# A change to a kernel

A Trainium2 kernel in raw Bass. Each change is traced through the code before it is run; then its result is given, and at the end why.

## The inputs

From the reference program:

~~~python
kernel_name = 'mk_recurrent_d1_jaxref_r4_f56dfe'
_drawn_inputs = setup_inputs
def setup_inputs(seed: int=0):
    np.random.seed(seed)
    _w = jnp.asarray
    def _L0_attn_setup():
        import jax, jax.numpy as jnp
        import numpy as np
        HEADS = 16
        key = jax.random.key(seed)
        ks = jax.random.split(key, 5)
        B, T, D = (2, 512, 512)
        s = 0.02
        return {'x': jax.random.normal(ks[0], (B, T, D), dtype=jnp.float32), 'Wq': jax.random.normal(ks[1], (D, D), dtype=jnp.float32) * s, 'Wk': jax.random.normal(ks[2], (D, D), dtype=jnp.float32) * s, 'Wv': jax.random.normal(ks[3], (D, D), dtype=jnp.float32) * s, 'Wo': jax.random.normal(ks[4], (D, D), dtype=jnp.float32) * s}
    _L0_attn_in = _L0_attn_setup()
    def _L0_ffn_setup():
        import jax, jax.numpy as jnp
        import numpy as np
        LN_EPS = 1e-05
        Q_EPS = 1e-05
        def ternary_quantize(w):
            scale = jnp.mean(jnp.abs(w))
            return jnp.clip(jnp.round(w / (scale + Q_EPS)), -1.0, 1.0)
        def layernorm(x, gamma, beta):
            mu = jnp.mean(x, axis=-1, keepdims=True)
            var = jnp.mean(jnp.square(x - mu), axis=-1, keepdims=True)
            return (x - mu) * jax.lax.rsqrt(var + LN_EPS) * gamma + beta
        key = jax.random.key(seed)
        k_x, k_w = jax.random.split(key)
        B, S, D_IN, D_OUT = (4, 512, 512, 512)
        x = jax.random.normal(k_x, (B, S, D_IN), dtype=jnp.float32)
        std = np.sqrt(2.0 / D_OUT).astype(np.float32)
        weight = jax.random.normal(k_w, (D_OUT, D_IN), dtype=jnp.float32) * std
        bias = jnp.zeros((D_OUT,), dtype=jnp.float32)
        ln_gamma = jnp.ones((D_IN,), dtype=jnp.float32)
        ln_beta = jnp.zeros((D_IN,), dtype=jnp.float32)
        return {'x': x, 'weight': weight, 'bias': bias, 'ln_gamma': ln_gamma, 'ln_beta': ln_beta}
    _L0_ffn_in = _L0_ffn_setup()
    _d = {'L0_attn_x': _L0_attn_in['x'], 'L0_attn_Wq': _L0_attn_in['Wq'], 'L0_attn_Wk': _L0_attn_in['Wk'], 'L0_attn_Wv': _L0_attn_in['Wv'], 'L0_attn_Wo': _L0_attn_in['Wo'], 'L0_ffn_weight': _L0_ffn_in['weight'], 'L0_ffn_bias': _L0_ffn_in['bias'], 'L0_ffn_ln_gamma': _L0_ffn_in['ln_gamma'], 'L0_ffn_ln_beta': _L0_ffn_in['ln_beta']}
    _x0 = _d['L0_attn_x']
    _d['L0_attn_x'] = jax.random.normal(jax.random.fold_in(jax.random.key(seed), 1), (2, 2048, 512), dtype=_x0.dtype)
    del _x0
    return _d
def setup_inputs(seed=0):
    import zlib
    import numpy as np
    out = dict(_drawn_inputs(seed))
    spreads = {'L0_ffn_bias': (0.0, 0.8), 'L0_ffn_ln_gamma': (1.0, 0.6), 'L0_ffn_ln_beta': (0.0, 0.8)}
    factors = {'L0_attn_Wq': 8.0, 'L0_attn_Wk': 8.0}
    for name, (base, spread) in spreads.items():
        noise = np.random.default_rng([zlib.crc32(name.encode()), seed]).standard_normal(out[name].shape)
        drawn = base * np.exp(spread * noise) if base else spread * noise
        out[name] = jnp.asarray(drawn.astype(out[name].dtype))
    for name, factor in factors.items():
        out[name] = (out[name] * factor).astype(out[name].dtype)
    return out
~~~

## The kernel

This version passes the check below. Parts that the changes do not touch are left out, as marked.

~~~python
from contextlib import ExitStack
import concourse.bass as bass
from concourse import mybir
F32 = mybir.dt.float32
F32R = mybir.dt.float32r
BF16 = mybir.dt.bfloat16
F16 = mybir.dt.float16
ACT = mybir.ActivationFunctionType
ALU = mybir.AluOpType
AX = mybir.AxisListType
P = 128
B, T, D, H = 2, 2048, 512, 16
DH = D // H
KT = D // P
HQ = P // DH
NQ = H // HQ
NQUAD = B * NQ
CW = 512
NCH = T // CW
CT = CW // P
NT = T // P
SCALE = float(T) ** -0.5
# ... lines 23 to 26 left out
NSTEP = sum(CT * c + CT for c in range(NCH))
STEPS = [(c, j) for c in range(NCH) for j in range(CT * c + CT)]
NPAIR = HQ // 2
START = 8
GROUPS = STEPS[::2]
NG = len(GROUPS)
FIRST = [GROUPS.index((c, 0)) for c in range(NCH)]
# ... lines 34 to 38 left out
def max_banks():
    banks = []
    for h in range(HQ):
        for i in range(NT):
            for f in range((i + 1) // CT):
                banks.append(([(h, i, f * CW, CW)], slice(h, h + 1), slice(i * MXC + f, i * MXC + f + 1)))
    for i in range(NT):
        w = (i + 1) % CT * P
        if w:
            slot = i * MXC + (i + 1) // CT
            heads = max(1, CW // w)
            for h in range(0, HQ, heads):
                banks.append(([(h + x, i, (i + 1) // CT * CW, w) for x in range(heads)], slice(h, h + heads), slice(slot, slot + 1)))
    return banks
def diagonal(seg):
    h, tile, k0, w = seg
    return k0 + w == (tile + 1) * P
def quarter_of(bank):
    return bank[0][0][1] // CT
MAXB = sorted(max_banks(), key=quarter_of)
NMB = len(MAXB)
ENDS = [sum(quarter_of(bank) <= q for bank in MAXB) for q in range(NCH)]
NLOW = ENDS[1]
def width(s):
    c, j = STEPS[s]
    return CW - max(0, j - CT * c) * P
def on_diagonal(s):
    c, j = STEPS[s]
    return j >= CT * c
def diagonals_before(s):
    return sum(on_diagonal(i) for i in range(s))
def summed(gr, last):
    c, j = GROUPS[gr]
    return not (last and c > 0 and j >= CT * c)
def summed_before(gr, last):
    return sum(summed(g, last) for g in range(gr))
# ... lines 75 to 84 stand in the diff
        order.append(("bank", q, k))
        if k + 1 in ENDS:
            due.append((len(order) + TURN_LAG, q, ENDS.index(k + 1)))
        if due and len(order) >= due[0][0]:
            order.append(("turn", *due.pop(0)[1:]))
    return order + [("turn", *d[1:]) for d in due]
def max_entries():
    early = max_order([(0, k) for k in range(NLOW)])
    pieces = [(0, 0, FIRST_STEPS, [(0, k) for k in range(NLOW, ENDS[2])]), (0, FIRST_STEPS, OWN_STEPS, [(0, k) for k in range(ENDS[2], NMB)])]
    for qn in range(NQUAD):
        if qn:
            pieces.append((qn, 0, OWN_STEPS, [(qn, k) for k in range(UPFRONT, NMB)]))
        pieces.append((qn, OWN_STEPS, NSTEP, [(qn + 1, k) for k in range(UPFRONT) if qn + 1 < NQUAD]))
    order = max_order([bank for piece in pieces for bank in piece[3]])
    shares, start = {}, 0
    for z, (qn, first, end, banks) in enumerate(pieces):
        upto = order.index(("bank", *banks[-1])) + 1 if banks else len(order)
# ... lines 102 to 111 stand in the diff
    return early + order, len(early), shares
ENTRIES, NEARLY, SHARES = max_entries()
def max_bank(n):
    return 1 + n % 2 if n < NEARLY else n % NBS
def used_before(n):
    held = [m for m in range(max(0, n - 2 * NBS), n) if max_bank(m) == max_bank(n)]
    return held[-1] if held else None
def banks_upto(n):
    return sum(e[0] == "bank" for e in ENTRIES[:n + 1])
def turns_upto(n):
    return sum(e[0] == "turn" for e in ENTRIES[:n + 1])
# ... lines 123 to 135 left out
def build(nc, x, Wq, Wk, Wv, Wo, Wf, bias, gamma, beta, out):
    top = ExitStack()
    with top:
# ... lines 139 to 144 left out
        q_hi = nc.dram_tensor("q_hi", [B * D, T], F32).ap()
        q_lo = nc.dram_tensor("q_lo", [B * D, T], F32).ap()
        k_hi = nc.dram_tensor("k_hi", [B * D, T], F32).ap()
        k_lo = nc.dram_tensor("k_lo", [B * D, T], F32).ap()
        v_quad = nc.dram_tensor("v_quad", [NQUAD * P, NT * P], F32).ap()
        v_cum = nc.dram_tensor("v_cum", [B * D, T], F32).ap()
        m_rows = nc.dram_tensor("m_rows", [NQUAD * NCH * HQ, CW], F32).ap()
        gate = nc.dram_tensor("gate", [B * T, D], F32).ap()
        num_t = nc.dram_tensor("num_t", [B * D, T], F32).ap()
        l_rows = nc.dram_tensor("l_rows", [B * H, T], F32).ap()
        r_rows = nc.dram_tensor("r_rows", [B * H, T], F32).ap()
# ... lines 156 to 161 left out
        ahead = sbuf(pa, "ahead", [P, 2 * P + 1], F32)
# ... lines 163 to 168 left out
        xh.append(sbuf(pa, "xh1", [P, KT, CW], F32R))
        xl.append(sbuf(pa, "xl1", [P, KT, CW], F32R))
# ... lines 171 to 197 left out
        acc = [[sbuf(pc, f"acc{i}_{p}", [P, 2, CW], F32) for p in range(NPAIR)] for i in range(2)]
        cum = [sbuf(pc, f"cum{i}", [P, CW], F32) for i in range(2)]
        E = [sbuf(pc, f"E{i}", [P, CW], F32) for i in range(2)]
        later = sbuf(pc, "later", [P, CW], F16)
        tot = sbuf(pc, "tot", [P, 1], F32)
        halves = [sbuf(pc, f"half{i}", [P, HQ, T // 2], F32R) for i in range(2)]
        Vs = [sbuf(pc, f"Vs{i}", [P, NT, P], F32) for i in range(2)]
        halves += [sbuf(pc, f"half{i}", [P, HQ, T // 2], F32R) for i in range(2, 8)]
# ... lines 206 to 218 left out
        gr = [sbuf(pd, f"gr{i}", [P, CT, D], F32) for i in range(2)]
# ... lines 220 to 222 left out
        lr = sbuf(pd, "lr", [P, H * T // P], F32)
# ... lines 224 to 227 left out
        at_half.append(sbuf(pd, "at_values", [P, 15 * 2 * P], F32))
# ... lines 229 to 232 left out
        at_half.append(sbuf(pd, "at_other", [P, 9 * 2 * P], F32))
# ... lines 234 to 253 left out
        P_full = sem("P_full")
# ... lines 255 to 260 left out
        xl_done = sem("xl_done")
# ... lines 262 to 265 left out
        yh_done = sem("yh_done")
# ... lines 267 to 270 left out
        vs_done = sem("vs_done")
# ... lines 272 to 284 left out
        cum_in = [sem(f"cum_in{i}") for i in range(2)]
        tot_in = sem("tot_in")
# ... lines 287 to 292 left out
        e_in = [sem(f"e_in{i}") for i in range(2)]
        S_full = sem("S_full")
        exp_done = sem("exp_done")
        pool_waited = sem("pool_waited")
# ... lines 297 to 300 left out
        later_done = sem("later_done")
        sum_done = sem("sum_done")
        L_full = sem("L_full")
        E_done = sem("E_done")
        sub_done = sem("sub_done")
        SE_done = sem("SE_done")
        NE_done = sem("NE_done")
# ... lines 308 to 331 left out
        AT_GATE, AT_KEYS, AT_VALUES, NPU = NQ, NQ + CT, 2 * NQ + CT, 2 * NQ + 2 * CT
        NCHUNK = B * NCH
        last_step = [STEPS.index((c, CT * c + CT - 1)) for c in range(NCH)]
        credited = [mrow_done, P_full, yl_done, V_full, vs_out, gs_done, cs_done, zb_done, carry_done, ost_done, lst_done, L_full, pv_done, sum_done, sel_done, later_done, SE_done, NE_done, exp_done, mx_done, sub_done, oo_done, sg_done, E_done,
                    *st_out, *gs_out, *cs_out, *ost_out, *lst_out, *oo_out, mul_done, al_done, D_full]
        block = top.enter_context(nc.Block())
        def phase_a_over(eng):
            for s in range(4):
                eng.wait_ge(st_out[s], START + NCHUNK * 2 * 32)
            eng.wait_ge(vs_out, START + NCHUNK * NQ * 16)
            for m in range(NQ):
                eng.wait_ge(cs_out[m], START + NCHUNK * 16)
            for s in range(2):
                eng.wait_ge(gs_out[s], START + NCHUNK * (CT // 2) * 16)
            eng.wait_ge(carry_done, START + NCHUNK * NQ)
            eng.wait_ge(T_full, KT + NCHUNK * KT)
            eng.wait_ge(V_full, START + NCHUNK * NQ)
            eng.wait_ge(P_full, START + NCHUNK * NPU)
        def attention_over(eng):
            for s in range(2):
                eng.wait_ge(ost_out[s], START + NQUAD * NCH // 2 * 16)
                eng.wait_ge(lst_out[s], START + NQUAD * NCH // 2 * 16)
            eng.wait_ge(L_full, START + NQUAD * NCH)
            eng.wait_ge(NE_done, START + NQUAD * NCH)
            eng.wait_ge(ost_done, START + NQUAD * NCH)
        def quads(body):
            for qn in range(NQUAD):
                body(qn, qn % 2, qn < NQUAD - 1, qn > 0)
        def numerators(b, c):
            return num_t[bass.ds(b * D, D), c * CW:(c + 1) * CW].rearrange("(k p) w -> p k w", p=P)
        all_banks = [bank[:] for bank in psM] + [bank[:] for bank in psS]
        WIDE = STEPS.index((3, 0)) * HQ
        def score_bank(n, last):
            return all_banks[(n - WIDE) % len(all_banks)] if last and n >= WIDE else psS[n % NBS][:]
        def weights(s, h):
            c, j = STEPS[s]
# ... lines 368 to 376 left out
        def chunks(body):
            for n in range(NCHUNK):
                body(n, n % NCH, n + 1 < NCHUNK)
        @block.sync
        def _(sp):
# ... lines 382 to 389 left out
            sp.dma_start(bias_b[:], bias.rearrange("(u n) -> u n", u=1).broadcast_to([P, D])).then_inc(bias_in, 16)
# ... lines 391 to 396 left out
            def load_half(qn, par, half):
                cols = slice(half * T // 2, (half + 1) * T // 2)
                def heads(a):
                    return a[bass.ds(qn * P, P), cols].rearrange("(h d) t -> d h t", d=DH)
                into = (kq_low, kq_high)[half][par]
                for g, (qa, ka) in enumerate(((q_hi, k_hi), (q_lo, k_hi), (q_hi, k_lo))):
                    rows = slice(g * DH, (g + 1) * DH)
                    sp.dma_start(Qs[par][half][rows].bitcast(F32), heads(qa)).then_inc(into, 16)
                    sp.dma_start(Ks[par][half][rows].bitcast(F32), heads(ka)).then_inc(into, 16)
            def load_ones(par, half):
                sp.dma_start(Ks[par][half][MROW:MROW + 1].bitcast(F32).rearrange("o h t -> o (h t)"),
                             ones[0:HQ * T // 2 // P, :]).then_inc(ones_in[par][half], 16)
            def load_values(qn, par):
                sp.dma_start(Vs[par][:], v_quad[bass.ds(qn * P, P), :].rearrange("p (j n) -> p j n", n=P)).then_inc(v_in[par], 16)
# ... lines 411 to 417 left out
            def load_chunk(m, c):
                i, cols = c % 2, slice(c * CW, (c + 1) * CW)
                sp.wait_ge(ost_out[i], START + (m * (NCH // 2) + c // 2) * 16)
                sp.dma_start(cum[i][:], v_cum[bass.ds(m * P, P), cols]).then_inc(cum_in[i], 16)
                if c == 0:
                    sp.wait_ge(sub_done, START + m * NCH)
                    sp.dma_start(tot[:], v_cum[bass.ds(m * P, P), T - 1:T],
                                 allow_slow_non_contiguous=True).then_inc(tot_in, 16)
                sp.wait_ge(lst_out[i], START + (m * (NCH // 2) + c // 2) * 16)
                sp.wait_ge(m0_out[c], (m + 1) * 16)
                for h in range(HQ):
                    sp.dma_start(E[i][h * DH:(h + 1) * DH, :],
                                 m_rows[bass.ds((NCH * m + c) * HQ + h, 1), :].broadcast_to([DH, CW])).then_inc(e_in[i], 16)
            def chunk(n, c, ahead):
# ... lines 432 to 437 left out
                    sp.wait_ge(lo_done, n * 2 * NQ + k + 1)
                    sp.dma_start(lo[rows, cols], st_lo[k % 4][:].bitcast(F32)).then_inc(st_out[k % 4], 16)
                for k in range(NQ):
                    store_parts(k)
                if n + 2 < NCHUNK:
                    load_x(n + 2)
# ... lines 444 to 449 stand in the diff
                    for k in range(4):
                        sp.wait_ge(st_out[k], START + 2 * 2 * 32)
                    sp.wait_ge(whi_done, 3)
                    sp.wait_ge(wlo_done, 3)
                    load_half(0, 0, 0)
                    load_ones(0, 0)
                if n == NCHUNK - 3:
# ... lines 457 to 467 stand in the diff
                    sp.dma_start(v_quad[bass.ds(b * D + m * P, P), cols].rearrange("p (j n) -> p j n", n=P),
                                 vs[:, :, m * P:(m + 1) * P]).then_inc(vs_out, 16)
                for m in range(NQ):
                    sp.wait_ge(cs_done, START + n * NQ + m + 1)
                    sp.dma_start(v_cum[bass.ds(b * D + m * P, P), cols], cs[m][:]).then_inc(cs_out[m], 16)
            chunks(chunk)
            phase_a_over(sp)
            def store_chunk(qn, c):
                i, cols = c % 2, slice(c * CW, (c + 1) * CW)
                sp.wait_ge(ost_done, START + qn * NCH + c + 1).then_inc(sp_waited, 1)
                sp.dma_start(num_t[bass.ds(qn * P, P), cols], cum[i][:]).then_inc(ost_out[i], 16)
                sp.wait_ge(lst_done, START + qn * NCH + c + 1).then_inc(sp_waited, 1)
                sp.dma_start(l_rows[bass.ds(qn * HQ, HQ), cols], E[i][::DH, :]).then_inc(lst_out[i], 16)
            for half in range(2):
                load_half(1, 1, half)
                load_ones(1, half)
            load_values(1, 1)
            def denominators(b):
                sp.dma_start(lr[:], l_rows[bass.ds(b * H, H), :].rearrange("r (a w) -> (r a) w", w=H * T // P)).then_inc(lr_in, 16)
            def reciprocals(b):
                sp.wait_ge(lrec_done, b + 1)
                sp.dma_start(r_rows[bass.ds(b * H, H), :].rearrange("r (a w) -> (r a) w", w=H * T // P), lr[:]).then_inc(r_out, 16)
                sp.wait_ge(r_out, (b + 1) * 16)
            def spread(b, c):
                for k in range(KT):
                    for h in range(HQ):
                        sp.dma_start(rb[c][h * DH:(h + 1) * DH, k, :],
                                     r_rows[bass.ds(b * H + k * HQ + h, 1), c * CW:(c + 1) * CW].broadcast_to([DH, CW])).then_inc(r_in[c], 16)
            def quad(qn, par, more, follows):
                if not more:
                    sp.wait_ge(pv_done, START + (NQUAD - 1) * NSTEP)
# ... lines 499 to 502 left out
                if follows:
                    store_chunk(qn - 1, NCH - 1)
                    load_chunk(qn, 1)
                    if more:
                        sp.wait_ge(pv_done, START + qn * NSTEP)
                        load_half(qn + 1, 1 - par, 1)
                        load_values(qn + 1, 1 - par)
                store_chunk(qn, 0)
# ... lines 511 to 517 stand in the diff
                store_chunk(qn, 1)
                store_maxima(qn, 3)
# ... lines 520 to 532 stand in the diff
                    sp.wait_ge(pv_done, START + qn * NSTEP + STEPS.index((NCH - 1, NT // 2)))
                    load_half(qn + 2, par, 0)
            quads(quad)
            store_chunk(NQUAD - 1, NCH - 1)
            attention_over(sp)
            sp.dma_start(ac[2][:], numerators(0, 2)).then_inc(ac_in[2], 16)
            spread(0, 2)
            def batch(b, more):
                if more:
                    denominators(b + 1)
                for c in range(NCH):
                    n = b * NCH + c
                    if c == 0:
                        sp.wait_ge(mul_done, START + n * KT)
                        spread(b, NCH - 1)
                        if more:
                            reciprocals(b + 1)
                    if more and c < NCH - 1:
                        sp.wait_ge(mul_done, START + (n + 1) * KT)
                        spread(b + 1, c)
# ... lines 553 to 555 left out
            for s in range(2):
                sp.wait_ge(oo_out[s], START + NCHUNK // 2 * 16)
        @block.gpsimd
        def _(pool):
# ... lines 560 to 564 left out
            g.affine_select(out=ident[:], in_=ones[:], compare_op=ALU.is_equal, fill=0.0, base=0,
                            pattern=[[1, P]], channel_multiplier=-1).then_inc(const_a, 1)
            pool.wait_ge(const_a, 4)
            def powers(n):
                for i, to in enumerate((rstd, r2[n % 2])):
                    pool.wait_ge(ve_done, 2 * n + i + 1)
                    g.tensor_tensor(to[:], ve[i][:], mhalf[:], ALU.pow).then_inc(rstd_done, 1)
# ... lines 572 to 585 left out
            g.affine_select(out=negm[:], in_=negm[:], compare_op=ALU.is_ge, fill=-BIG, base=CW - P,
                            pattern=[[-1, CW]], channel_multiplier=1).then_inc(const_c, 1)
            pool.wait_ge(const_c, 3)
            masks_none = mx[:].rearrange("p (h t) c -> p h t c", h=HQ)[:, :, NT - 1, CT]
            g.affine_select(out=masks_none, in_=masks_none, compare_op=ALU.is_gt, fill=-BIG, base=P - 1,
                            pattern=[[0, HQ]], channel_multiplier=-1).then_inc(const_c, 1)
            for n in range(2, NCHUNK):
                powers(n)
            def quad(qn, par, more, follows):
                exps = qn * NSTEP * HQ
                def select(s):
                    c, j = STEPS[s]
                    o = (j - CT * c) * P
                    for p in range(NPAIR):
                        pool.wait_ge(exp_done, START + exps + s * HQ + 2 * p + 2).then_inc(pool_waited, 1)
                        tile = (Pb[s % RING][:, 2 * p:2 * p + 2] if j else acc[c % 2][p])[:, :, o:o + P]
                        g.affine_select(out=tile, in_=tile, compare_op=ALU.is_ge, fill=0.0, base=0,
                                        pattern=[[0, 2], [1, P]], channel_multiplier=-1).then_inc(sel_done, 1)
                def add(gr):
                    c, j = GROUPS[gr]
                    s = 2 * gr + 1
                    o = max(0, j + 1 - CT * c) * P
                    if j == 0:
                        pool.wait_ge(pv_done, START + qn * NSTEP + s)
                    for p in range(NPAIR):
                        heads, to = slice(2 * p, 2 * p + 2), acc[c % 2][p]
                        if on_diagonal(s):
                            pool.wait_ge(sel_done, START + (qn * NDIAG + diagonals_before(s)) * NPAIR + p + 1).then_inc(pool_waited, 1)
                        else:
                            pool.wait_ge(exp_done, START + exps + s * HQ + 2 * p + 2)
# ... lines 616 to 621 stand in the diff
                        select(s)
                        select(s + 1)
                        if j > CT * c and summed(gr, not more):
                            add(gr - 1)
# ... lines 626 to 642 stand in the diff
                    pool.wait_ge(ac_in[c], (b + 1) * 16)
                    pool.wait_ge(r_in[c], (b + 1) * H * 16)
                    for k in range(KT):
                        g.tensor_tensor(ac[c][:, k, :], ac[c][:, k, :], rb[c][:, k, :], ALU.mult).then_inc(mul_done, 1)
        @block.scalar
        def _(act):
            a = nc.scalar
# ... lines 650 to 655 left out
            def y_high(m, k):
                a.activation(yh[:, k, :], turn_bank(m, k)[:], ACT.Identity, bias=zeros[:, 0:1], scale=gam[:, k:k + 1]).then_inc(yh_done, 1)
# ... lines 658 to 662 left out
            for k in range(KT):
                act.wait_ge(xl_done, k + 1)
# ... lines 665 to 667 left out
            for k in range(KT):
                a.activation(xh[1][:, k, 0:P], zeros[:, 0:P], ACT.Identity, bias=bet[:, k:k + 1], scale=1.0).then_inc(bet_done, 1)
# ... lines 670 to 681 left out
            def chunk(n, c, ahead):
                def high(k):
                    act.wait_ge(P_full, START + n * NPU + (k if k < NQ else AT_KEYS + k - NQ) + 1)
# ... lines 685 to 694 left out
                for k in range(KT):
                    high(NQ + k)
                    max_rows(early_share(n, early_slot("keys", k)))
                    if ahead:
# ... lines 699 to 702 left out
                for j in range(CT):
                    act.wait_ge(P_full, START + n * NPU + AT_VALUES + j + 1)
                    a.copy(vs[:, j, :], psP[j % 4][:]).then_inc(vs_done, 1)
            chunks(chunk)
            def exps(qn, s, last=False):
                c, j = STEPS[s]
# ... lines 709 to 711 left out
                else:
                    act.wait_ge(pv_done, START + qn * NSTEP + s - RING + 1)
                    if s % 2:
                        act.wait_ge(sum_done, START + (qn * NG + summed_before(max(0, s // 2 - 1), last) - (s < 2)) * NPAIR)
                for h in range(HQ):
                    act.wait_ge(S_full, (qn * NSTEP + s) * HQ + h + 1)
                    a.activation(weights(s, h)[:, o:], score_bank(s * HQ + h, last)[:, o:], ACT.Exp, scale=SCALE).then_inc(exp_done, 1)
# ... lines 719 to 735 stand in the diff
                        exps(qn + 1, 0)
            quads(quad)
            def high(n, c):
                act.wait_ge(D_full, START + (n - 1) * CT)
                for k in range(KT):
                    act.wait_ge(mul_done, START + n * KT + k + 1)
                    a.copy(ah[c % 2][:, k, :], ac[c][:, k, :]).then_inc(ah_done, 1)
            def load_xg(n, c):
                act.dma_start(xr[c % 2][:], x_v[n]).then_inc(xg_in[c % 2], 16)
                act.dma_start(gr[c % 2][:], gate_v[n]).then_inc(xg_in[c % 2], 16)
# ... lines 746 to 748 left out
            def batch(b, more):
                for c in range(NCH):
                    n = b * NCH + c
                    follows = more or c < NCH - 1
# ... lines 753 to 757 left out
                    if more and c < NCH - 1:
# ... lines 759 to 765 left out
        def _(dve):
# ... lines 767 to 777 left out
            def normal(n):
# ... lines 779 to 781 left out
                for j in range(CT):
                    ins = v.tensor_scalar(xn[:, j, :], xt[:, j, :], mv[:, j, 0:1], rstd[:, j:j + 1], ALU.subtract, ALU.mult)
                ins.then_inc(xt_used, 1)
                v.tensor_tensor(vr[:], mv[:, :, 1], rstd[:], ALU.mult).then_inc(vr_done, 1)
                dve.wait_ge(vr_done, 2 * n + 1)
                v.tensor_tensor(vr[:], vr[:], rstd[:], ALU.mult).then_inc(vr_done, 1)
                dve.wait_ge(vr_done, 2 * n + 2)
                v.tensor_scalar(ve[1][:], vr[:], EPS, None, ALU.add).then_inc(ve_done, 1)
            def x_low(m, k):
                dve.wait_ge(yh_done if m else xh_done, m * KT + k + 1)
                v.tensor_tensor(xl[m % 2][:, k, :], turn_bank(m, k)[:], xh[m % 2][:, k, :].bitcast(F32), ALU.subtract).then_inc(xl_done, 1)
            def y_low(m, k):
                dve.wait_ge(yh_done, m * KT + k + 1)
                v.scalar_tensor_tensor(out=yl[:, k, :], in0=turn_bank(m, k)[:], scalar=gam[:, k:k + 1], in1=yh[:, k, :].bitcast(F32),
                                       op0=ALU.mult, op1=ALU.subtract).then_inc(yl_done, 1)
# ... lines 797 to 805 left out
            v.tensor_scalar(wsc[:, 0:1], psW[:, 0:1], 1.0 / (D * D), EPS, ALU.mult, ALU.add).then_inc(wprep, 1)
            dve.wait_ge(wprep, 1)
            v.tensor_scalar(wsc[:, 1:2], wsc[:, 0:1], 0.5, None, ALU.mult).then_inc(wprep, 1)
            v.tensor_scalar(wsc[:, 2:3], wsc[:, 0:1], -0.5, None, ALU.mult).then_inc(wprep, 1)
# ... lines 810 to 816 left out
            for k in range(KT):
                dve.wait_ge(bet_done, k + 1)
                v.scalar_tensor_tensor(out=xl[1][:, k, 0:P], in0=ones[:], scalar=bet[:, k:k + 1], in1=xh[1][:, k, 0:P].bitcast(F32),
                                       op0=ALU.mult, op1=ALU.subtract).then_inc(betl_done, 1)
            def maxima(entries):
                flat = mx[:].rearrange("p (h t) c -> p h (t c)", h=HQ)
                for n in entries:
                    kind, m, *rest = ENTRIES[n]
                    if kind == "bank":
                        segs, heads, slots = MAXB[rest[0]]
                        w, ns, nh = segs[0][3], len(segs), heads.stop - heads.start
                        dve.wait_ge(M_full, n + 1)
                        bank = all_banks[max_bank(n)]
                        if diagonal(segs[0]):
                            for z, (h, tile, k0, _) in enumerate(segs):
                                part = bank[:, z * w:(z + 1) * w]
                                slot = tile * MXC + k0 // CW
                                ins = v.tensor_tensor_reduce(out=part, in0=part, in1=negm[:, CW - w:], scale=1.0, scalar=-3e38,
                                                             op0=ALU.add, op1=ALU.max, accum_out=flat[:, h, slot:slot + 1])
                        else:
                            ins = v.tensor_reduce(flat[:, heads, slots], bank[:, 0:ns * w].rearrange("p (a b c) -> p a b c", a=nh, c=w),
# ... lines 838 to 841 left out
            def row_maxima(m, c):
                dve.wait_ge(mx_done, START + m * NMB + ENDS[c])
# ... lines 844 to 847 left out
            def chunk(n, c, ahead):
                def low(k):
                    dve.wait_ge(hi_done, n * 2 * NQ + k + 1)
                    v.tensor_tensor(st_lo[k % 4][:], psP[k % 4][:], st_hi[k % 4][:].bitcast(F32), ALU.subtract).then_inc(lo_done, 1)
                if n == EARLY_CHUNKS[0]:
                    dve.wait_ge(const_c, FOR_MAXIMA)
# ... lines 854 to 859 stand in the diff
                low(2)
                maxima(early_share(n, early_slot("queries", 2)))
                low(3)
                maxima(early_share(n, early_slot("queries", 3)))
                if n == 0:
                    dve.wait_ge(B_full, 1)
# ... lines 866 to 868 left out
                for j in range(CT):
                    dve.wait_ge(P_full, START + n * NPU + AT_GATE + j + 1)
                    dve.wait_ge(gs_done, START + n * CT + max(0, j - 1))
                    v.scalar_tensor_tensor(out=zb[j % 2][:], in0=psP[j % 4][:], scalar=r2[n % 2][:, j:j + 1], in1=bias_b[:],
                                           op0=ALU.mult, op1=ALU.add).then_inc(zb_done, 1)
                    maxima(early_share(n, early_slot("gate", j)))
                for k in range(KT):
                    low(NQ + k)
                    maxima(early_share(n, early_slot("keys", k)))
# ... lines 878 to 883 stand in the diff
                    dve.wait_ge(carry_done, START + n * NQ)
                    v.tensor_tensor_scan(cs[m][:], psT[m][:], zeros[:], 0.0 if c == 0 else carry[:, m:m + 1],
                                         ALU.add, ALU.add).then_inc(cs_done, 1)
                for m in range(NQ):
# ... lines 888 to 893 stand in the diff
            def numerators(qn, c):
                i, k = c % 2, qn * NCH + c
                dve.wait_ge(pv_done, START + qn * NSTEP + last_step[c] + 1)
                dve.wait_ge(SE_done, START + k + 1)
                v.tensor_tensor(cum[i][:], psO[:], cum[i][:], ALU.add).then_inc(ost_done, 1)
            def denominators(qn, c):
                i, k = c % 2, qn * NCH + c
                dve.wait_ge(L_full, START + k + 1)
                dve.wait_ge(NE_done, START + k + 1)
                v.tensor_tensor(E[i][:], psL[:], E[i][:], ALU.add).then_inc(lst_done, 1)
            def quad(qn, par, more, follows):
                for gr, (c, j) in enumerate(GROUPS):
                    if j == 0 and (c > 0 or follows):
                        numerators(*((qn, c - 1) if c else (qn - 1, NCH - 1)))
                    for s in (2 * gr, 2 * gr + 1):
                        for h in range(HQ):
# ... lines 910 to 916 stand in the diff
                            dve.wait_ge(wo_done, 1)
                            v.tensor_tensor(wo_l[:], wo_s[:], wo_h[:].bitcast(F32), ALU.subtract).then_inc(wo_done, 1)
                if not more:
                    numerators(qn, NCH - 1)
                    denominators(qn, NCH - 1)
            quads(quad)
# ... lines 923 to 927 left out
            def batch(b, more):
                for c in range(NCH):
                    n = b * NCH + c
                    if more or c < NCH - 1:
                        low(n + 1, (c + 1) % NCH)
                    if more and c == 0:
                        reciprocals(b + 1)
                    dve.wait_ge(xg_in[c % 2], (b * 2 + c // 2 + 1) * 32)
                    dve.wait_ge(oo_out[c % 2], START + (b * 2 + c // 2) * 16)
                    for j in range(CT):
                        dve.wait_ge(D_full, START + n * CT + j + 1)
                        v.tensor_tensor(sg[j % 2][:], psD[4 * (c % 2) + j][:], gr[c % 2][:, j, :], ALU.mult).then_inc(sg_done, 1)
# ... lines 940 to 943 left out
        def _(pe):
            t = nc.tensor
            pe.wait_ge(const_a, 4)
            def transposes(bank, src, at, full):
                for j in range(CT):
                    ins = t.transpose(bank[:, j * P:(j + 1) * P], src[:, j, at * P:(at + 1) * P], ident[:])
# ... lines 950 to 974 left out
            def max_scores(entries):
                for n in entries:
                    kind, m, *rest = ENTRIES[n]
                    bank, before = all_banks[max_bank(n)], used_before(n)
                    if before is not None and ENTRIES[before][0] == "bank":
# ... lines 980 to 982 left out
                    if kind == "turn":
                        c = rest[0]
                        pe.wait_ge(mtop_done, 2 * (NCH * m + c + 1)).then_inc(pe_waited, 1)
                        t.transpose(bank[0:2 * HQ * CT, 0:P], mtop[:, c, :], ident[:]).then_inc(M_full, 1)
                        continue
                    Q, K, (segs, _, _) = Qs[m % 2], Ks[m % 2], MAXB[rest[0]]
# ... lines 989 to 992 left out
                    for z, (h, tile, k0, w) in enumerate(segs):
                        half = k0 // (T // 2)
                        ins = t.matmul(bank[:, z * w:(z + 1) * w], Q[tile // HALF][0:STACK, h, tile % HALF * P:(tile % HALF + 1) * P],
                                       K[half][0:STACK, h, k0 - half * T // 2:k0 - half * T // 2 + w],
                                       start=(z == 0), stop=(z == len(segs) - 1), skip_group_check=True)
# ... lines 998 to 1004 left out
            def chunk(n, c, ahead):
                X, XL = xh[n % 2], xl[n % 2]
                def product(bank, parts, weights=None):
                    for a, (left, right) in enumerate(parts):
                        if n == 0 and weights is not None and a != 1:
                            pe.wait_ge((whi_done, None, wlo_done)[a], weights + 1)
                        for k in range(KT):
                            ins = t.matmul(psP[bank][:], left(k), right(k), start=(a + k == 0),
                                           stop=(a == len(parts) - 1 and k == KT - 1))
                    ins.then_inc(P_full, 1)
                def part(src, cols=slice(None)):
# ... lines 1016 to 1026 stand in the diff
                for j in range(CT):
                    pe.wait_ge(lo_done, n * 2 * NQ + j + 1)
                    cols = slice(j * P, (j + 1) * P)
                    product(j, [(part(yh, cols), part(wf_t)), (part(yl, cols), part(wf_t))])
                    early(n, early_slot("gate", j))
                for m in range(NQ):
                    pe.wait_ge(zb_done, START + n * CT + m + 1)
                    cols = slice(m * P, (m + 1) * P)
                    product(m, [(part(w_hi[1], cols), part(X)), (part(w_hi[1], cols), part(XL)), (part(w_lo[1], cols), part(X))], 1)
                    early(n, early_slot("keys", m))
                    if ahead:
                        turn_x(n + 1, m)
                for j in range(CT):
# ... lines 1040 to 1045 stand in the diff
                        pe.wait_ge(yl_done, START + min(n + 2, NCHUNK) * KT - 1 + m)
                    elif n:
                        pe.wait_ge(cs_done, START + (n - 1) * NQ + m + 1)
                        taken = [e for e in range(min((n - EARLY_CHUNKS[0] + 1) * EARLY_SHARE, NEARLY))] if n in EARLY_CHUNKS else []
                        if taken:
                            pe.wait_ge(mx_done, START + banks_upto(taken[-1]))
                            pe.wait_ge(mrow_done, START + turns_upto(taken[-1]))
                    else:
# ... lines 1054 to 1059 stand in the diff
                o = max(0, j - CT * c) * P
                n = s * HQ + h
                if j == 0 and h == 0:
                    pe.wait_ge(mrow_in[c], (qn + 1) * HQ * 16)
                    if qn < 2 and c % 2 == 0:
                        pe.wait_ge(ones_in[qn][c // 2], 16)
                        pe.wait_ge((kq_low, kq_high)[c // 2][qn], 96)
                if last and WIDE <= n < WIDE + NBS:
                    pe.wait_ge(mrow_done, START + 4 * NQUAD)
                elif last and n >= WIDE:
                    pe.wait_ge(exp_done, START + qn * NSTEP * HQ + n - len(all_banks) + 1)
                elif n >= NBS:
                    pe.wait_ge(exp_done, START + qn * NSTEP * HQ + n - NBS + 1)
                elif qn > 0:
                    pe.wait_ge(exp_done, START + qn * NSTEP * HQ)
                t.matmul(score_bank(n, last)[:, o:], Ks[par][j // HALF][0:MROW + 1, h, j % HALF * P:(j % HALF + 1) * P],
                         Qs[par][c // 2][0:MROW + 1, h, c % 2 * CW + o:(c % 2 + 1) * CW], start=True, stop=True).then_inc(S_full, 1)
            for h in range(HQ):
                scores(0, 0, 0, h)
            def quad(qn, par, more, follows):
                V = Vs[par]
                def values(s):
                    c, j = STEPS[s]
# ... lines 1083 to 1087 left out
                    for h in range(HQ):
# ... lines 1089 to 1091 left out
                        else:
                            pe.wait_ge(exp_done, START + (qn * NSTEP + s) * HQ + h + 1)
# ... lines 1094 to 1096 left out
                    if j > 0 and j % 2 == 0 or not summed(s // 2, not more):
# ... lines 1098 to 1103 left out
                def row_sums(qn, c, final):
                    last = FIRST[c + 1] if c + 1 < NCH else NG
# ... lines 1106 to 1110 left out
                def run(s, ahead, slots):
                    for h in range(HQ):
                        if ahead:
                            scores(*ahead, s, h, not more)
# ... lines 1115 to 1117 left out
                if qn == 0:
                    pe.wait_ge(cs_done, START + NCHUNK * NQ)
                def ahead(s):
                    if s + 2 < NSTEP:
                        run(s + 2, (qn, par), s)
                    elif s + 2 > NSTEP and more:
# ... lines 1124 to 1126 left out
                for gr, (c, j) in enumerate(GROUPS):
                    s = 2 * gr
                    ahead(s)
                    if on_diagonal(s):
                        ahead(s + 1)
                    values(s)
                    if j == 0 and (c > 0 or follows):
                        row_sums(*((qn, c - 1, not more) if c else (qn - 1, NCH - 1, False)))
                    if not on_diagonal(s):
                        ahead(s + 1)
                    values(s + 1)
                if not more:
                    row_sums(qn, NCH - 1, True)
            quads(quad)
            pe.wait_ge(ost_done, START + NQUAD * NCH)
            pe.wait_ge(lst_done, START + NQUAD * NCH)
# ... lines 1143 to 1163 left out
def kernel(**inputs):
# ... lines 1165 to 1169 left out
    for name in _INS:
        a = np.ascontiguousarray(inputs[name])
        arrays[f"in_{name}"] = a
        args.append(nc.dram_tensor(f"in_{name}", a.shape, mybir.dt.from_np(a.dtype), kind="ExternalInput").ap())
    out = nc.dram_tensor("out_0", (B, T, D), F32, kind="ExternalOutput").ap()
# ... lines 1175 to 1177 left out
~~~

## The check

Each version is built for the chip and then run in the instruction-level simulator with its race detector on. The run must end, and the outputs must be finite and agree with the reference within bounds. A version can fail by a data race, a semaphore race, a deadlock, NaN or inf, wrong values, a read of memory that it has not written, or a refusal by the build. The simulator fills memory that was never written with NaN and refuses most reads of bytes that still belong to an earlier tile.

## Change 1, to the kernel above

~~~diff
--- before.py
+++ after.py
@@ -75,10 +75,25 @@
 OWN_STEPS = 19
 FIRST_STEPS = 8
 TURN_LAG = 4
-def step_time(s):
-    return width(s) + P
-OWN = NMB * sum(step_time(s) for s in range(OWN_STEPS)) // sum(step_time(s) for s in range(NSTEP))
-UPFRONT = NMB - OWN
+def step_room(s):
+    c, j = STEPS[s]
+    ahead = STEPS[(s + 2) % NSTEP]
+    scores = 1.1 + 4.4 * (CW - max(0, ahead[1] - CT * ahead[0]) * P) / CW
+    section = 1.5 * width(s) / CW
+    return scores / 2.5 + section - (1 if j == 0 else 0)
+def bank_cost(bank):
+    segs = bank[0]
+    if diagonal(segs[0]):
+        return sum(0.15 + 0.47 * w / CW for _, _, _, w in segs)
+    return 0.7
+COSTS = [bank_cost(bank) for bank in MAXB]
+ROOM = [step_room(s) for s in range(NSTEP)]
+UPFRONT = min(k for k in range(NMB) if sum(COSTS[k:]) * sum(ROOM) <= sum(COSTS) * sum(ROOM[:OWN_STEPS]))
+def masked_keys(qn, gr):
+    found = [(qn, c) for c in range(NCH) if gr == FIRST[c] + (c > 0) and (c or qn == 0)]
+    if gr == FIRST[NCH - 1] + 4 and qn + 1 < NQUAD:
+        found.append((qn + 1, 0))
+    return found
 def max_order(banks):
     order, due = [], []
     for q, k in banks:
@@ -102,10 +117,16 @@
         if z == len(pieces) - 1:
             first, end = first, first + 2
         steps = [(s, h) for s in range(first, end) for h in range(HQ)]
-        whole, past, k = sum(step_time(s) for s, _ in steps), 0, start
+        costs = [COSTS[e[2]] if e[0] == "bank" else 0.4 for e in order[start:upto]]
+        whole, cost, past, spent, k = sum(ROOM[s] for s, _ in steps), sum(costs), 0, 0, start
         for s, h in steps:
-            past += step_time(s)
-            to = start + (upto - start) * past // whole
+            past += ROOM[s]
+            to = k
+            while to < upto and (spent + costs[to - start] / 2) * whole < cost * past:
+                spent += costs[to - start]
+                to += 1
+            if (s, h) == steps[-1]:
+                to = upto
             shares[qn, s, h] = range(len(early) + k, len(early) + to)
             k = to
         start = upto
@@ -444,6 +465,12 @@
                 for j in range(CT):
                     sp.wait_ge(gs_done, START + n * CT + j + 1)
                     sp.dma_start(gate_t[n * CT + j], gs[j % 2][:]).then_inc(gs_out[j % 2], 16)
+                if n == NCHUNK - 1:
+                    sp.wait_ge(P_full, START + n * NPU + AT_GATE + CT)
+                    load_half(0, 0, 1)
+                    load_ones(0, 1)
+                    load_chunk(0, 0)
+                    load_values(0, 0)
                 for k in range(NQ, 2 * NQ):
                     store_parts(k)
                 if n == EARLY_CHUNKS[0] - 1:
@@ -457,11 +484,6 @@
                     store_maxima(0, 0)
                 if n == NCHUNK - 1:
                     store_maxima(0, 1)
-                    sp.wait_ge(P_full, START + n * NPU + AT_GATE + CT)
-                    load_chunk(0, 0)
-                    load_values(0, 0)
-                    load_half(0, 0, 1)
-                    load_ones(0, 1)
                     load_chunk(0, 1)
                 sp.wait_ge(vs_done, (n + 1) * CT)
                 for m in range(NQ):
@@ -511,7 +533,6 @@
                 store_maxima(qn, 2)
                 load_chunk(qn, 2)
                 if not more:
-                    reciprocals(0)
                     for i in range(2):
                         sp.wait_ge(ost_out[i], START + NQ * NCH // 2 * 16)
                         sp.dma_start(ac[i][:], numerators(0, i)).then_inc(ac_in[i], 16)
@@ -520,13 +541,13 @@
                 load_chunk(qn, 3)
                 if more:
                     store_maxima(qn + 1, 0)
-                else:
-                    spread(0, 0)
                 store_chunk(qn, 2)
                 if more:
                     load_chunk(qn + 1, 0)
                     store_maxima(qn + 1, 1)
                 else:
+                    reciprocals(0)
+                    spread(0, 0)
                     sp.wait_ge(wo_done, 2)
                     spread(0, 1)
                 if qn + 2 < NQUAD:
@@ -616,6 +637,17 @@
                         if j > 0:
                             pool.wait_ge(sum_done, START + (qn * NG + summed_before(gr, not more)) * NPAIR + p - 1)
                         g.tensor_tensor(to[:, :, o:], to[:, :, o:], Pb[s % RING][:, heads, o:], ALU.add).then_inc(sum_done, 1)
+                def later_keys(qn, c):
+                    i, k = c % 2, qn * NCH + c
+                    pool.wait_ge(NE_done, START + k).then_inc(pool_waited, 1)
+                    g.iota(later[:], pattern=[[-1, CW]], base=T - 1 - c * CW, channel_multiplier=0,
+                           allow_small_or_imprecise_dtypes=True).then_inc(later_done, 1)
+                    pool.wait_ge(sub_done, START + k + 1)
+                    pool.wait_ge(E_done, START + k + 1)
+                    g.tensor_tensor(cum[i][:], cum[i][:], E[i][:], ALU.mult).then_inc(SE_done, 1)
+                    pool.wait_ge(SE_done, START + k + 1)
+                    pool.wait_ge(later_done, START + k + 1)
+                    g.tensor_tensor(E[i][:], later[:], E[i][:], ALU.mult).then_inc(NE_done, 1)
                 for gr, (c, j) in enumerate(GROUPS):
                     s = 2 * gr
                     if on_diagonal(s):
@@ -626,17 +658,8 @@
                             add(gr)
                     else:
                         add(gr)
-                    if gr == FIRST[c] + (c > 0):
-                        i, k = c % 2, qn * NCH + c
-                        pool.wait_ge(NE_done, START + k).then_inc(pool_waited, 1)
-                        g.iota(later[:], pattern=[[-1, CW]], base=T - 1 - c * CW, channel_multiplier=0,
-                               allow_small_or_imprecise_dtypes=True).then_inc(later_done, 1)
-                        pool.wait_ge(sub_done, START + k + 1)
-                        pool.wait_ge(E_done, START + k + 1)
-                        g.tensor_tensor(cum[i][:], cum[i][:], E[i][:], ALU.mult).then_inc(SE_done, 1)
-                        pool.wait_ge(SE_done, START + k + 1)
-                        pool.wait_ge(later_done, START + k + 1)
-                        g.tensor_tensor(E[i][:], later[:], E[i][:], ALU.mult).then_inc(NE_done, 1)
+                    for masked in masked_keys(qn, gr):
+                        later_keys(*masked)
             quads(quad)
             with pool.Fori(0, B) as b:
                 for c in range(NCH):
@@ -719,17 +742,19 @@
                     if s >= 2:
                         max_rows(max_share(qn, s - 2, h))
             exps(0, 0)
+            def exp_masked(qn, c):
+                i = c % 2
+                act.wait_ge(e_in[i], (qn * (NCH // 2) + c // 2 + 1) * HQ * 16)
+                a.activation(E[i][:], E[i][:], ACT.Exp, scale=SCALE).then_inc(E_done, 1)
+                act.wait_ge(cum_in[i], (qn * (NCH // 2) + c // 2 + 1) * 16)
+                if c == 0:
+                    act.wait_ge(tot_in, (qn + 1) * 16)
+                a.activation(cum[i][:], cum[i][:], ACT.Identity, bias=tot[:, 0:1], scale=-1.0).then_inc(sub_done, 1)
             def quad(qn, par, more, follows):
                 for gr, (c, j) in enumerate(GROUPS):
                     exps(qn, 2 * gr + 1, not more)
-                    if gr == FIRST[c] + (c > 0):
-                        i = c % 2
-                        act.wait_ge(e_in[i], (qn * (NCH // 2) + c // 2 + 1) * HQ * 16)
-                        a.activation(E[i][:], E[i][:], ACT.Exp, scale=SCALE).then_inc(E_done, 1)
-                        act.wait_ge(cum_in[i], (qn * (NCH // 2) + c // 2 + 1) * 16)
-                        if c == 0:
-                            act.wait_ge(tot_in, (qn + 1) * 16)
-                        a.activation(cum[i][:], cum[i][:], ACT.Identity, bias=tot[:, 0:1], scale=-1.0).then_inc(sub_done, 1)
+                    for masked in masked_keys(qn, gr):
+                        exp_masked(*masked)
                     if gr + 1 < NG:
                         exps(qn, 2 * gr + 2, not more)
                     elif more:
@@ -854,6 +879,8 @@
                 if ahead:
                     moments(n + 1)
                 low(0)
+                if n:
+                    sums(n - 1)
                 low(1)
                 if ahead:
                     normal(n + 1)
@@ -878,6 +905,8 @@
                     if ahead:
                         x_low(n + 1, k)
                         y_low(n + 1, k)
+            def sums(n):
+                c = n % NCH
                 for m in range(NQ):
                     dve.wait_ge(V_full, START + n * NQ + m + 1)
                     dve.wait_ge(cs_out[m], START + n * 16)
@@ -888,6 +917,7 @@
                     dve.wait_ge(cs_done, START + n * NQ + m + 1)
                     v.tensor_copy(carry[:, m:m + 1], cs[m][:, CW - 1:CW]).then_inc(carry_done, 1)
             chunks(chunk)
+            sums(NCHUNK - 1)
             def reciprocals(b):
                 dve.wait_ge(lr_in, (b + 1) * 16)
                 v.reciprocal(lr[:], lr[:]).then_inc(lrec_done, 1)
@@ -910,7 +940,7 @@
                             maxima(max_share(qn, s, h))
                     if j == 0 and (c > 0 or follows):
                         denominators(*((qn, c - 1) if c else (qn - 1, NCH - 1)))
-                        if c == 1 and not more:
+                        if c == NCH - 1 and not more:
                             reciprocals(0)
                             dve.wait_ge(wo_in, 16)
                             v.tensor_copy(wo_h[:], wo_s[:]).then_inc(wo_done, 1)
@@ -1016,11 +1046,15 @@
                     return lambda k: src[:, k, cols]
                 for m in range(NQ):
                     cols = slice(m * P, (m + 1) * P)
-                    pe.wait_ge(vs_done, (n - 1) * CT + m + 1) if n else pe.wait_ge(xl_done, KT)
+                    pe.wait_ge(xl_done, (n + 1) * KT)
+                    if n:
+                        pe.wait_ge(vs_done, (n - 1) * CT + m + 1)
                     if n == 0 and m == NQ - 1:
                         pe.wait_ge(wprep, 1)
                     product(m, [(part(w_hi[0], cols), part(X)), (part(w_hi[0], cols), part(XL)), (part(w_lo[0], cols), part(X))], 0)
                     early(n, early_slot("queries", m))
+                    if n and m == 0:
+                        turn_values(n - 1)
                 if n == 0:
                     gate_weights()
                 pe.wait_ge(yl_done, START + (n + 1) * KT)
@@ -1040,6 +1074,7 @@
                     pe.wait_ge(lo_done, n * 2 * NQ + NQ + j + 1)
                     cols = slice(j * P, (j + 1) * P)
                     product(j, [(part(X, cols), part(w_hi[2])), (part(XL, cols), part(w_hi[2])), (part(X, cols), part(w_lo[2]))], 2)
+            def turn_values(n):
                 pe.wait_ge(vs_done, (n + 1) * CT)
                 for m in range(NQ):
                     if m < 2:
@@ -1054,6 +1089,7 @@
                         pe.wait_ge(bias_done, 1)
                     transposes(psT[m], vs, m, V_full)
             chunks(chunk)
+            turn_values(NCHUNK - 1)
             pe.wait_ge(vs_done, NCHUNK * CT)
             def scores(qn, par, s, h, last=False):
                 c, j = STEPS[s]
~~~

### Trace

1. Inventory in diff order.
- `step_room`, `bank_cost`, `UPFRONT`, `masked_keys`: scheduling constants.
- `max_entries`: spreads entries by cost.
- sync, n=7: `load_half(0,0,1)`, `load_ones`, `load_chunk(0,0)` and `load_values` move ahead of the key stores.
- sync, last quad: `reciprocals(0)` and `spread(0,0)` move later.
- gpsimd and scalar: the masked-key work on `cum`, `E`, `later`, `tot` is moved for c=0.
- vector: `sums(n)` moves into chunk n+1; `reciprocals(0)` and the `wo` split move from c==1 to c==3.
- tensor: an `xl_done` wait is added and `turn_values(n)` moves into chunk n+1 (`vs`, `psT`, `V_full`).

2. Constants. STEPS has 4+8+12+16=40 entries and GROUPS 20, so FIRST=[0,2,6,12]. Banks per quarter are 11, 27, 43, 59, so ENDS=[11,38,81,140]. ROOM over steps 0..18 sums to about 57.9 and over 19..39 to about 66.5, a fraction of 0.465. COSTS are about 7.1, 18.3, 29.5, 40.7 by quarter, total 95.6, so the tail must be at most 44.5 and UPFRONT is about 75. The final `(s, h) == steps[-1]` forces `to = upto`, so no entry is lost.

3. Do the turns arrive before the scores that need them? Scores of step s+2 are issued in slot s, and scalar handles entries of share s-2 in `exps(s)`. For c=3 (step 24, slot 22) the turn must be in share 21 or earlier. It sits four banks past the quad's last one, so it falls in the piece starting at step 19. That piece takes roughly 2.5 units of cost per step, so the fifth entry lands around step 20. In the last quad the only entry is that turn, placed in steps 19..20. For c=2 in quad 0 the limit is share 9. The second piece costs about 41.1 against 35.2 of room, so step 8 admits 2.82*1.17=3.3. Four banks at 0.7 plus half of 0.4 is 3.0, so the turn is in step 8. For later quads it lands near step 3. These suspicions close.

4. Moved masked-key work. `masked_keys` gives (0,0) at gr 0, then c=1,2,3 at gr 3, 7, 13, and (qn+1,0) at gr 16. The index k=4*qn+c therefore stays increasing, and `pool.wait_ge(NE_done, START + k)` matches. Is the data available at gr 16? Sync runs `store_maxima(qn+1,0)`, `store_chunk(qn,2)`, then `load_chunk(qn+1,0)`. The store needs numerators and denominators of (qn,2), done by vector at gr 12. The quarter-0 turn is about the 16th entry after step 19, near step 24, and scalar handles it near step 26, before its wait following `exps(33)`. `sub_done >= START+(qn+1)*4` is reached at gr 13. The thresholds `(qn*2 + c//2 + 1)` are unchanged in form: (1,0) waits for 3 batches of 64 DMAs on `e_in[0]`, and exactly three have been issued. No cycle appears.

5. Buffers at gr 16. Could `cum[0]` or `E[0]` still belong to (qn,2)? `load_chunk` waits `ost_out[0]` and `lst_out[0]` before reloading, and full completion counts mean the stores are finished, as the Trainium skill's DMA page states. `later` is rewritten only after `NE_done` k. `tot` is reloaded only after the fourth `sub_done`. Closed.

6. Last quad. Vector reaches `reciprocals(0)` at gr 12 after `denominators(7,2)`. Sync waits `lrec_done` after `store_chunk(7,2)`, whose requirements are that denominator and the numerators before it. The `wo` split follows without needing sync again, provided `lr_in` and `wo_in` were issued. The lines near 499 that issue them are left out and untouched. `spread(0,0)` still follows `r_out`. No cycle.

7. Vector `sums` and sync in phase A. Sync in chunk n waits `cs_done` n only after it has issued `load_x(n+2)`, the gate stores, the key stores and the `vs` stores. Vector in chunk n+1 does `moments(n+2)`, `low(0)`, `sums(n)`. `low(0)` needs the first product of chunk n+1, whose staging slot was freed by key stores already issued. `turn_values(n)` follows that product and its early slot on the tensor queue. For n=0, chunk 1 serves cs values 1..4. For n=6, chunk 7 does. For n=7 the trailing calls exist on both engines. `carry_done` still counts n*NQ, and `c = n % NCH` is defined in `sums`. No deadlock appears.

8. `psT` banks. `turn_values(n-1)` with m=0,1 waits `yl_done` START+(n+1)*4-1 and START+(n+1)*4, reached in chunk n-1. m=2,3 wait `cs_done` of the chunk before, or `bias_done` in `turn_values(0)`. Next, `turn_x(n+1)` rewrites `turn_bank`: has vector read the transposed values? Tensor has by then waited `lo_done` for queries 1..3, and `sums(n-1)` precedes `low(1)` on vector. Closed.

9. Early maxima against `psT`. `taken` covers only entries through chunk n-1's share, while `early(n, queries 0)` now precedes `turn_values(n-1)`. Does that slot hold entries? Vector calls `maxima` only for queries 2, 3, gate and keys, ten calls in all, which suggests that queries 0 and 1 are empty. The bodies of `early` and `early_slot` are left out. A wait there on the previous chunk's `cs_done` at queries 0 would block, but no printed line shows one. This stays the main residual risk.

10. `vs` reuse. Scalar rewrites `vs[:, j]` in chunk n after `P_full` of the value products, which come after `turn_values(n-1)` on the tensor queue. The Trainium skill's TensorE page says MATMULs complete in program order, so the transposes have read `vs`. `xl_done >= (n+1)*KT` is met by `x_low(n)` in chunk n-1: 8 for n=1, 32 for n=7.

11. Sync at n=7. `load_chunk(0,0)` waits `m0_out[0] >= 16`. `store_maxima(0,0)` stands directly under `if n == NCHUNK - 3`, so it runs at n=5. The batch-0 data in `q_hi`, `v_quad` and `v_cum` were written at n<=3. Sync saw `cs_done` of n=6, behind which vector had waited `cs_out` through chunk 5. For SBUF, the destinations may overlie phase A buffers. The retained wait `P_full ... AT_GATE + CT` was implied by the key `lo_done` waits in the old place and is implied by the `gs_done` waits in the new one. Buffers needed for values were already excluded by the old place. Key weights and staging are the new exposure; their addresses are left out. No printed line shows an overlap.

12. Weighing. Counts, order and cycles close on the printed lines. The riskiest new access is the n=7 load into the attention buffers before the key products, closed by the `P_full` gate wait as far as visible. Next is the value transpose after the first early slot, closed by vector having no maxima there. If something fails, a race from aliased space is likelier than a hang. The forecast is a pass.

Verdict before the run: it passes the check (chance of passing: 73 in 100).

### Result

The version passed the check. It also gave the right result on a Trainium2 chip.

## Why change 1 passed

A near version failed with a data race:

~~~text
RaceCondition: Single-core race (core 0)
READ(xl1) without proper synchronization with prior op WRITE(xl1) which is DVE instruction #76, but this READ is only synchronized with DVE instructions through #75.
Prior Instruction I-7261 : DVE TensorTensor wait:S[yh_done]>=8 out=[dt.float32r@xl1_set+1536:[[2048, 128], [1, 512]]] in=[dt.float32@psT1_set:[[512, 128], [1, 512]], dt.float32@xh1_set+1536:[[2048, 128], [1, 512]]] op=AluOpType.subtract  update:S[xl_done]++1
[cut]
~~~

From that version to this one:

~~~diff
--- before.py
+++ after.py
@@ -80,5 +80,5 @@
     ahead = STEPS[(s + 2) % NSTEP]
     scores = 1.1 + 4.4 * (CW - max(0, ahead[1] - CT * ahead[0]) * P) / CW
-    section = width(s) / CW * (2 if j and j % 2 == 0 else 1)
+    section = 1.5 * width(s) / CW
     return scores / 2.5 + section - (1 if j == 0 else 0)
 def bank_cost(bank):
@@ -1047,5 +1047,7 @@
                 for m in range(NQ):
                     cols = slice(m * P, (m + 1) * P)
-                    pe.wait_ge(vs_done, (n - 1) * CT + m + 1) if n else pe.wait_ge(xl_done, KT)
+                    pe.wait_ge(xl_done, (n + 1) * KT)
+                    if n:
+                        pe.wait_ge(vs_done, (n - 1) * CT + m + 1)
                     if n == 0 and m == NQ - 1:
                         pe.wait_ge(wprep, 1)
~~~

The fragile place is the first product of each chunk after `turn_values` moved. `product(0, ...)` reads `part(XL)`, four slices that vector's `x_low` wrote during the previous chunk. In the older kernel, chunk 1 had no `xl_done` wait. Its protection was the tail of chunk 0: for m=1 the transposes waited `yl_done` at START+2*4-1+1 = START+8, and `y_low(1, 3)` follows `x_low(1, 3)` on vector. Change 1 puts those transposes after the first product, so that cover arrives too late.

The value products still wait `lo_done` up to 8, but `low(NQ + 3)` stands before `x_low(n + 1, 3)`. That likely is the message's #75, with #76 the write to `xl1_set+1536`, slice k=3, waiting `yh_done>=8`. The message names xl1 and this writer, not the reader; the reader is likely the first query product of chunk 1.

`pe.wait_ge(xl_done, (n + 1) * KT)` demands 8 in chunk 1 and 32 in chunk 7, the whole of `x_low(n)`. The deciding rule, shown by the message and the code, is that a reader needs a wait covering the last write; a wait on an earlier vector instruction does not cover it. The version with this wait passed the check and was right on the chip. The near version on a chip: not run.

The trace in hindsight. The forecast was right, but step 10 only showed that the new `xl_done` wait can be met (8 for n=1, 32 for n=7). No step said that moving `turn_values` removed the `yl_done` cover of `xl`, so the central risk was passed over.

Step 4 is false in "three batches of 64 DMAs": `load_chunk` issues HQ = 4 DMAs per batch, 64 counts, so the wait is for 12 DMAs and 192 counts.

Step 9 rested on the left-out bodies of `early` and `early_slot`, and step 11 on left-out addresses. The pass settles both doubts for this build: no hang at the first query slot and no reported race in the earlier loads.

To carry over. When a block holding waits moves behind another instruction on the same queue, check every operand of the instruction now in front for a wait that reaches the last write of it, including waits the moved block gave it only indirectly.
